# Two-slot buffering of the DMA-transpose path for the expert blocks: row and column buffers, gather slots and the order of work on ScalarE and GpSimd

A Trainium2 kernel in raw Bass, reviewed for correctness before it was run.

## The reference

~~~python
import numpy as np
import jax
import jax.numpy as jnp
def _softmax(x, axis=-1):
    return jax.nn.softmax(x, axis=axis)
def _gelu(x):
    return jax.nn.gelu(x, approximate=True)
def _silu(x):
    return jax.nn.silu(x)
def _sigmoid(x):
    return jax.nn.sigmoid(x)
def _layernorm(x, axis=-1, eps=1e-05):
    m = jnp.mean(x, axis=axis, keepdims=True)
    v = jnp.var(x, axis=axis, keepdims=True)
    return (x - m) / jnp.sqrt(v + eps)
def _scatter_add(tgt, idx, src, axis=0):
    return tgt.at[idx].add(src)
def _segment_sum(src, seg, n):
    return jax.ops.segment_sum(src, seg, n)
kernel_name = 'mk_adaln_ffn_d1_seqx_r4_1ecc4f'
def setup_inputs(seed: int=0):
    np.random.seed(seed)
    _w = jnp.asarray
    def _rec_inputs():
        import jax
        import jax.numpy as jnp
        _rk = jax.random.key(seed)
        x = 7.22e-05 + 1 * jax.random.normal(jax.random.fold_in(_rk, 1), (8, 256, 1024), jnp.float32)
        _lenS = 256 - jax.random.randint(jax.random.fold_in(_rk, 7), (8,), 0, max(1, 256 // 4) + 1, jnp.int32)
        _lenS2 = 256 - jax.random.randint(jax.random.fold_in(_rk, 8), (8,), 0, max(1, 256 // 4) + 1, jnp.int32)
        itok_B_2_6 = jax.random.randint(jax.random.fold_in(_rk, 11), (8,), 2, 7, jnp.int32)
        return (x, itok_B_2_6)
    x, itok_B_2_6 = _rec_inputs()
    def _L0_cond_setup():
        import jax, jax.numpy as jnp
        import numpy as np
        B, N, H, F = (4, 128, 1024, 2752)
        L, R, RANK = (1, 16, 16)
        SCALE = 0.5
        key = jax.random.key(seed)
        ks = jax.random.split(key, 12)
        nrm = lambda k, shape, fan: jax.random.normal(k, shape, jnp.float32) * fan ** (-0.5)
        inp = {'x': jax.random.normal(ks[0], (B, N, H), jnp.float32), 'W_gate': nrm(ks[1], (F, H), H), 'W_up': nrm(ks[2], (F, H), H), 'W_down': nrm(ks[3], (H, F), F), 'A_gate': nrm(ks[4], (L, R, RANK, H), H), 'B_gate': nrm(ks[5], (L, R, F, RANK), RANK), 'A_up': nrm(ks[6], (L, R, RANK, H), H), 'B_up': nrm(ks[7], (L, R, F, RANK), RANK), 'A_down': nrm(ks[8], (L, R, RANK, F), F), 'B_down': nrm(ks[9], (L, R, H, RANK), RANK), 'lora_indices': jax.random.randint(ks[10], (B,), 0, R), 'layer_idx': 0}
        return inp
    _L0_cond_all = _L0_cond_setup()
    _L0_cond_in = {k: v for k, v in _L0_cond_all.items() if k in ('W_gate', 'W_up', 'W_down', 'A_gate', 'B_gate', 'A_up', 'B_up', 'A_down', 'B_down')}
    del _L0_cond_all
    def _L0_ffn_setup():
        import jax, jax.numpy as jnp
        import numpy as np
        TOP_K = 2
        key = jax.random.key(seed)
        k0, k1, k2 = jax.random.split(key, 3)
        B, S, D, H, E = (4, 512, 1024, 1024, 8)
        sc = 1.0 / np.sqrt(D).astype(np.float32)
        x = jax.random.normal(k0, (B, S, D), dtype=jnp.float32)
        W_gate = jax.random.normal(k1, (D, E), dtype=jnp.float32) * sc
        b_gate = jnp.zeros((E,), dtype=jnp.float32)
        W_e = jax.random.normal(k2, (E, D, H), dtype=jnp.float32) * sc
        b_e = jnp.zeros((E, H), dtype=jnp.float32)
        return {'x': x, 'W_gate': W_gate, 'b_gate': b_gate, 'W_e': W_e, 'b_e': b_e}
    _L0_ffn_all = _L0_ffn_setup()
    _L0_ffn_in = {k: v for k, v in _L0_ffn_all.items() if k in ('W_gate', 'b_gate', 'W_e', 'b_e')}
    del _L0_ffn_all
    return {'x': x, 'itok_B_2_6': itok_B_2_6, 'L0_cond_W_gate': _L0_cond_in['W_gate'], 'L0_cond_W_up': _L0_cond_in['W_up'], 'L0_cond_W_down': _L0_cond_in['W_down'], 'L0_cond_A_gate': _L0_cond_in['A_gate'], 'L0_cond_B_gate': _L0_cond_in['B_gate'], 'L0_cond_A_up': _L0_cond_in['A_up'], 'L0_cond_B_up': _L0_cond_in['B_up'], 'L0_cond_A_down': _L0_cond_in['A_down'], 'L0_cond_B_down': _L0_cond_in['B_down'], 'L0_ffn_W_gate': _L0_ffn_in['W_gate'], 'L0_ffn_b_gate': _L0_ffn_in['b_gate'], 'L0_ffn_W_e': _L0_ffn_in['W_e'], 'L0_ffn_b_e': _L0_ffn_in['b_e']}
def reference(x, itok_B_2_6, L0_cond_W_gate, L0_cond_W_up, L0_cond_W_down, L0_cond_A_gate, L0_cond_B_gate, L0_cond_A_up, L0_cond_B_up, L0_cond_A_down, L0_cond_B_down, L0_ffn_W_gate, L0_ffn_b_gate, L0_ffn_W_e, L0_ffn_b_e):
    import jax
    import jax.numpy as jnp
    def _L0_cond_ref(x, W_gate, W_up, W_down, A_gate, B_gate, A_up, B_up, A_down, B_down, lora_indices, layer_idx):
        import jax, jax.numpy as jnp
        import numpy as np
        B, N, H, F = (4, 128, 1024, 2752)
        L, R, RANK = (1, 16, 16)
        SCALE = 0.5
        def lora_add(base, inp, A, B):
            Ab = A[layer_idx][lora_indices]
            Bb = B[layer_idx][lora_indices]
            t = jnp.einsum('bri,bni->bnr', Ab, inp)
            return base + jnp.einsum('bor,bnr->bno', Bb, t) * SCALE
        gate = lora_add(jnp.einsum('bnh,fh->bnf', x, W_gate), x, A_gate, B_gate)
        up = lora_add(jnp.einsum('bnh,fh->bnf', x, W_up), x, A_up, B_up)
        act = jax.nn.silu(gate) * up
        down = lora_add(jnp.einsum('bnf,hf->bnh', act, W_down), act, A_down, B_down)
        return down
    def _L0_ffn_ref(x, W_gate, b_gate, W_e, b_e):
        import jax, jax.numpy as jnp
        import numpy as np
        TOP_K = 2
        logits = x @ W_gate + b_gate
        _, top_idx = jax.lax.top_k(logits, TOP_K)
        y_all = jax.nn.relu(jnp.einsum('bsd,edh->bseh', x, W_e) + b_e)
        y = jnp.take_along_axis(y_all, top_idx[..., None], axis=2)
        return y.mean(axis=2)
    x = x + _L0_ffn_ref(_L0_cond_ref(x, L0_cond_W_gate, L0_cond_W_up, L0_cond_W_down, L0_cond_A_gate, L0_cond_B_gate, L0_cond_A_up, L0_cond_B_up, L0_cond_A_down, L0_cond_B_down, itok_B_2_6, 0), L0_ffn_W_gate, L0_ffn_b_gate, L0_ffn_W_e, L0_ffn_b_e)
    return x
_drawn_inputs = setup_inputs
def setup_inputs(seed=0):
    import zlib
    import numpy as np
    out = dict(_drawn_inputs(seed))
    spreads = {'L0_ffn_b_gate': (0.0, 0.1), 'L0_ffn_b_e': (0.0, 0.1)}
    factors = {}
    for name, (base, spread) in spreads.items():
        noise = np.random.default_rng([zlib.crc32(name.encode()), seed]).standard_normal(out[name].shape)
        drawn = base * np.exp(spread * noise) if base else spread * noise
        out[name] = jnp.asarray(drawn.astype(out[name].dtype))
    for name, factor in factors.items():
        out[name] = (out[name] * factor).astype(out[name].dtype)
    return out
~~~

## The kernel before

This version passed the check below.

Parts that the change does not touch are left out, as marked.

~~~python
from contextlib import ExitStack
import concourse.bass as bass
from concourse import mybir
F32 = mybir.dt.float32
F32R = mybir.dt.float32r
BF16 = mybir.dt.bfloat16
I32 = mybir.dt.int32
U32 = mybir.dt.uint32
U16 = mybir.dt.uint16
ALU = mybir.AluOpType
ACT = mybir.ActivationFunctionType
AX = mybir.AxisListType
T = 2048
H = 1024
F = 2752
NG = 2
NC = 22
NP = 21
NE = 8
ET = 12
NB = 41
TB = 4
RW = 3
OPS = 228
LO1 = 149
D0 = 150
NM = 39
STAGES = 7
FIRST_M = [0, 5, 11, 16, 21, 27, 33]
REM_M = {1: 10, 4: 26, 5: 32, 6: 38}
REM = {1: (0, 0), 4: (0, 1), 5: (1, 0), 6: (1, 1)}
WOP = [(0, 0), (0, 2), (1, 1), (1, 0), (0, 3), (1, 3), (1, 2)]
XO = {"B11": 0, "B21": 1, "T1": 2, "B22": 3, "T2": 4, "T3": 5, "T4": 6}
XORD = ["B11", "B21", "T1", "B22", "T2", "T3", "T4"]
X_FIRST = ["B11", "B21", "T1", "T2", "B22", "T3", "T4"]
OP_X = ["B11", "B21", "T1", "T2", "B22", "T3", "T4"]
# ... lines 37 to 50 left out
AT_POS = {pos(q, j): (q, j) for q in range(NP) for j in range(7)}
# ... lines 52 to 80 left out
def build(nc, xp, xn, wp, agu, bgu, bdn, itok, wgt, wgb, bg, we, be, cst_f, cst_i, ident_d, ut_d, out):
# ... lines 82 to 86 left out
    with ctx:
        def sb(name, shape, dt):
            return ctx.enter_context(nc.sbuf_tensor(name, shape, dt))
        def sem(name):
            return ctx.enter_context(nc.semaphore(name))
        R = sb("R", [128, 32768], F32R)
# ... lines 93 to 96 left out
        FT = sb("FT", [128, 20 * 512], F32)
        ytp = sb("ytp", [128, 1024], F32)
        brw = sb("brw", [128, 1024], F32)
        ident = sb("ident", [128, 128], F32)
        ut = sb("ut", [128, 256], BF16)
# ... lines 102 to 120 left out
        PS = ctx.enter_context(nc.psum_tensor("PS", [128, 8, 512], F32))
        def tile(i, n=1):
            return FT[:, i * 512:(i + n) * 512]
        S_T, E_T, SG_T, AT_T, SP_T, ST_T, JK_T = 0, 4, 7, 11, 15, 18, 19
        SET_C, SET_U, SET_E = SG_T, AT_T, SP_T
# ... lines 126 to 130 left out
        A_O, ACT_O, AD_O, TT_O, BT_O = 16384, 22528, 25600, 28672, 30720
# ... lines 132 to 147 left out
        TT = R[0:96, TT_O:TT_O + 2048].rearrange("p (w q n) -> p w q n", w=2, q=2)
# ... lines 149 to 186 left out
        s_z, s_e0, s_ev = sem("s_z"), sem("s_e0"), sem("s_ev")
        s_yst, s_y1, s_y2 = sem("s_yst"), sem("s_y1"), sem("s_y2")
        s_wb = [sem("s_wb0"), sem("s_wb1")]
        s_lm, s_L, s_yt = sem("s_lm"), sem("s_L"), sem("s_yt")
        s_lt, s_lc, s_lg = sem("s_lt"), sem("s_lc"), sem("s_lg")
        s_x0 = sem("s_x0")
        s_v = sem("s_v")
        s_m, s_oe = sem("s_m"), sem("s_oe")
        s_el = sem("s_el")
        s_rk = sem("s_rk")
        s_ep, s_ee = sem("s_ep"), sem("s_ee")
        s_ge = [sem("s_ge0"), sem("s_ge1")]
        s_pos, s_ob = sem("s_pos"), sem("s_ob")
        s_f, s_f0, s_f1 = sem("s_f"), sem("s_f0"), sem("s_f1")
        s_oh, s_pm, s_meta = sem("s_oh"), sem("s_pm"), sem("s_meta")
        s_bias, s_zc, s_ba = sem("s_bias"), sem("s_zc"), sem("s_ba")
        s_gd = [sem(f"s_gd{i}") for i in range(3)]
        s_tp, s_tc, s_tlo = sem("s_tp"), sem("s_tc"), sem("s_tlo")
        s_blk, s_zr, s_sc = sem("s_blk"), sem("s_zr"), sem("s_sc")
        s_de, s_dt, s_rc = sem("s_de"), sem("s_dt"), sem("s_rc")
        y_d = nc.dram_tensor("y_scratch", (T, H), F32).ap()
        act_d = nc.dram_tensor("act_scratch", (NG, STAGES, 5, 128, 2, 512), F32).ap()
        wt_d = nc.dram_tensor("wt_scratch", (4, 5, 128, 2, 512), F32).ap()
        ag_d = nc.dram_tensor("ag_scratch", (128, 4, 256), F32).ap()
        ad_d = nc.dram_tensor("ad_scratch", (NG, 128, 4, 352), F32).ap()
        xt_d = nc.dram_tensor("xt_scratch", (4, 2, 128, 2, 512), F32).ap()
        tok1 = cf[:, 0:16]
        io8 = cf[:, 16:24]
        thr = cf[:, 64:80]
        tri = cf[:, 80:208]
        io128 = cf[:, 208:336]
        io_b = io128[:, 0:NB]
        dump = cf[:, 336:337]
        cB = ci[:, 0:22]
        cD = ci[:, 22:24]
        AB = tile(SET_C, 4)
        sbuf2 = tile(SET_U, 4).rearrange("p (a n) -> p a n", a=4)
        ybuf = tile(0, 6).rearrange("p (a n) -> p a n", a=3)
        rows16 = brw[:, :].bitcast(U16)
        cols16 = tile(SET_E, 2).bitcast(U16).rearrange("p (c r) -> p c r", r=128)
        def pair(ap):
            return ap.rearrange("p (a n) -> p a n", a=2)
        def lo_of(g, n):
            return g * LO1 + n + 1
        def pe_op(g, n):
            return g * OPS + n + 1
        def pe_m(g, m):
            return g * OPS + D0 + 2 * m + 2
        def pe_a(j):
            g, jj = divmod(j, 35)
            return pe_m(g, FIRST_M[jj // 5] + jj % 5)
        def c_of(g, q, k):
            return g * 85 + 4 * q + k + 1
        def st_all(g):
            return 16 * 70 * (g + 1)
        def x_at(g, o, h):
            return g * 14 + 2 * (XORD if g else X_FIRST).index(o) + h + 1
        ev_base = {1: 0, 2: 4, 3: 8, 4: 12, 5: 16, 6: 20, 7: 24}
        def ev_of(g, s, i):
            return g * 28 + ev_base[s] + i + 1
        z_base = [0, 3, 7, 10, 13, 17, 21, 24]
        def wait_z(e, g, s, i):
            if s in (0, 2, 3, 6) and i == 3:
                e.wait_ge(s_pe, pe_m(g, FIRST_M[s] + 4))
            else:
                e.wait_ge(s_z, g * 28 + z_base[s] + i + 1)
        def bank(s, i):
            return (4 * min(s, 6) + i) % 7
        def b_after(n):
            g, i = divmod(n, 26)
            if i < NP:
                return s_pe, pe_op(g, pos(i, 6))
            if i == NP:
                return s_pe, pe_op(g, 149)
            return s_z, g * 28 + [7, 17, 21, 28][i - 22]
        block = ctx.enter_context(nc.Block())
        sp = Jobs()
        act = Jobs()
# ... lines 265 to 351 left out
        def mix_dst(r, o):
            if r < 10:
                return wt_d[o, r // 2, :, r % 2, :]
            return xt_d[o, (r - 10) // 2, :, (r - 10) % 2, :]
        AG0 = [FT[:, E_T * 512:E_T * 512 + 608], FT[:, E_T * 512 + 608:E_T * 512 + 1216], brw[:, 0:608], ytp[:, 0:608]]
        def store_first(e):
            e.wait_ge(s_ar, 64)
# ... lines 359 to 366 left out
        AS_FIRST, AS_HALF, AS_ALL = 64, 128, 192
        def load_ag(e):
            e.wait_ge(s_as, AS_ALL)
            e.wait_ge(s_bl, 48)
            e.dma_start(brw[:, :], ag_d.rearrange("p b n -> p (b n)")).then_inc(s_ag, 16)
        def load_ad(e, g):
            e.wait_ge(s_as, AS_ALL)
# ... lines 374 to 395 left out
        def y_rows(g, w, h, t0, t1):
            b = g * 1024 + w * 512
            return y_d[b + t0 * 128:b + t1 * 128, h * 512:(h + 1) * 512].rearrange("(t p) n -> p t n", p=128)
        def store_y(e, g, s, t0, t1):
            w, h = {1: (0, 0), 4: (0, 1), 6: (1, 0), 7: (1, 1)}[s]
            e.wait_ge(s_ev, ev_of(g, s, t1 - 1))
            base = {1: SET_C, 4: SET_C, 6: SET_E, 7: SET_U}[s]
            last = s_yst if g < NG - 1 or s < 6 else s_y2 if s == 6 else s_y1
            e.dma_start(y_rows(g, w, h, t0, t1),
# ... lines 405 to 438 left out
        MIX = [14 * (r // 2) + [24.8, 33.0][r % 2] for r in range(14)]
# ... lines 440 to 575 left out
        def gather_ag(e):
            e.wait_ge(s_idx, 3)
            for bi in range(4):
                e.indirect_dma_start(out=AG0[bi], out_offset=None, in_=agu,
                                     in_offset=ioa(idx_a[:, bi:bi + 1])).then_inc(s_ar, 16)
        def gather_row(e, r):
# ... lines 582 to 586 left out
            else:
                e.wait_ge(s_as, AS_HALF)
            e.indirect_dma_start(out=row_buf(r), out_offset=None, in_=agu,
                                 in_offset=ioa(idx_a[:, r:r + 1])).then_inc(s_rr, 16)
        def gather_b(e, g, p, w):
# ... lines 592 to 597 left out
            for j in range(2):
                e.indirect_dma_start(out=brw[0:96, j * 512:(j + 1) * 512], out_offset=None,
                                     in_=bgu.rearrange("(r a) n -> r (a n)", a=2),
                                     in_offset=ioa(idx_b[0:96, 4 * g + 2 * w + j, p:p + 1])).then_inc(s_br, 16)
        def gather_d(e, g, i):
            e.wait_ge(s_bl, g * 48 + 44 + i)
            w, h = divmod(i, 2)
            for j in range(2):
                e.indirect_dma_start(out=brw[0:96, j * 512:(j + 1) * 512], out_offset=None, in_=bdn,
                                     in_offset=ioa(idx_d[0:96, 4 * g + 2 * w + j, h:h + 1])).then_inc(s_br, 16)
        def b_val(g, p, t, w):
            return g * 48 + 4 * p + 2 * w + t + 1
        def d_lo(e, g, m):
            i = at["d", g, m]
            e.wait_ge(s_hi, g * (LO1 + 2 * NM) + LO1 + 2 * m + 2)
            n = op_m(g, m)
            e.tensor_tensor(slot2(n, 1), pair(raw_t(i)), slot2(n, 0), ALU.subtract).then_inc(s_lp, 1)
        for g in range(NG):
            for q in range(NP):
                if g or q >= 2:
                    pool.add(op(g, 0.5 if q == 1 else 7 * q - (6.5 if q else 4.6)), mix_w, g, q)
            for p in range(10):
                pool.add(op(g, 14 * p) + 16.9, mix_act, g, p)
            for m in range(NM):
                pool.add(op_m(g, m) - 3.5, d_lo, g, m)
            for p in range(11):
                for w in range(2):
                    if p == 0:
                        key = op(g, [0.45, 3.4][w] if g else [-1.0, 0.4][w])
                    else:
                        key = op(g, 14 * p + [-4.0, 0.45][w])
                    pool.add(key, gather_b, g, p, w)
            for i in range(4):
                pool.add(op_m(g, FIRST_M[[1, 4, 5, 6][i]]) - 1.5, gather_d, g, i)
        pool.add(-20, gather_ag)
        for r in range(4, 8):
            pool.add([3.2, 3.3, 11.6, 11.7][r - 4], gather_row, r)
        for r in range(14):
            pool.add(MIX[r], mix, r)
        RT = tile(18, 2)
        OR = tile(0, 4).bitcast(BF16).rearrange("p (q r) -> p q r", r=128)
        OB = FT[:, 15 * 512:15 * 512 + 32 * NB].bitcast(BF16).rearrange("p (s t a b) -> p s t a b", s=2, t=16, a=2)
        def block_hots(e):
            for s in range(2):
                e.wait_ge(s_pos, s + 1)
                e.tensor_tensor(OB[:, s, :, 1], OB[:, s, :, 0], tok1[:, 0:1].rearrange("p (t b) -> p t b", b=1)
                                .to_broadcast([128, 16, NB]), ALU.mult).then_inc(s_ob, 1)
                e.wait_ge(s_ob, 2 * s + 1)
                e.tensor_tensor(OB[:, s, :, 0], OB[:, s, :, 0], thr.rearrange("p (t b) -> p t b", b=1)
                                .to_broadcast([128, 16, NB]), ALU.mult).then_inc(s_ob, 1)
        def early_y(b):
            return brw[:, :] if b == 0 else ybuf[:, 2, :]
        def gather_y(e, b):
            if b < 2:
                e.wait_ge(s_ee, 3)
                e.wait_ge(s_yst, 16 * 6)
                if b == 0:
                    e.wait_ge(s_bl, 48 * NG)
                else:
                    e.wait_ge(s_al, 68)
                e.indirect_dma_start(out=early_y(b), out_offset=None, in_=y_d[0:128 * ET, :],
                                     in_offset=ioa(gidx[:, b:b + 1])).then_inc(s_ge[b], 16)
                return
            if b in (2, 3):
                e.wait_ge(s_pm, b - 1)
            if b == 2:
                e.wait_ge(s_tp, 2)
            if b in (5, 6):
                e.wait_ge(s_tp, b - 2)
            if b >= 7:
                e.wait_ge(s_de, b - 6)
            e.indirect_dma_start(out=ybuf[:, b % 3, :], out_offset=None, in_=y_d,
                                 in_offset=ioa(gidx[:, b:b + 1])).then_inc(s_gd[b % 3], 16)
        pool.add(op_m(1, 38), gather_y, 0)
        pool.add(op_m(1, 38) + 0.1, gather_y, 1)
        def y_lo(e, b):
            e.wait_ge(s_tc, b + 1)
            e.tensor_tensor(ring_t(b % 2, 1), ytp[:, :], ring_t(b % 2, 0), ALU.subtract).then_inc(s_tlo, 1)
        def add_bias(e, b):
            side, ready = 0, 16
            if b >= 2:
                side = e.value_load(meta[0:1, b:b + 1], min_val=0, max_val=1)
                ready = e.value_load(meta[0:1, 2 * NB + b:2 * NB + b + 1], min_val=16, max_val=16 * NE)
            e.wait_ge(s_zc, b + 1)
            e.wait_ge(s_bias, ready)
            z = sbuf2[:, 2 * (b % 2):2 * (b % 2) + 2, :].rearrange("p a n -> p (a n)")
            e.tensor_tensor(z, z, AB[:, bass.ds(e.snap(side * 1024), 1024)] if b >= 2 else AB[:, 0:1024], ALU.add).then_inc(s_ba, 1)
        def scatter(e, b):
            e.wait_ge(s_zr, b + 1)
            if b:
                e.wait_ge(s_sc, 16 * b)
            else:
                e.wait_ge(s_x0, 16 * 17)
            e.indirect_dma_start(out=out, out_offset=ioa(sidx[:, b:b + 1]),
                                 in_=sbuf2[:, 2 * (b % 2):2 * (b % 2) + 2, :].rearrange("p a n -> p (a n)"),
                                 in_offset=None, compute_op=ALU.add).then_inc(s_sc, 16)
        def hi_free(e, G, n=1):
            if G + n - 1 >= 6:
                e.wait_ge(s_pe, G + n - 1 - 6 + 1)
        def w_src(g, n):
            if n >= 147:
                return w_raw(g, 42, n - 147)
            q, j = AT_POS[n]
            if j in (0, 1, 6):
                return w_raw(g, 2 * q + (j == 6), int(j > 0))
            return tile(S_T + j - 2)
        def w_hi(e, g, n):
            q, j = AT_POS.get(n, (NP, 0))
            if n >= 147:
                arrived(e, at["w", g, 42])
# ... lines 708 to 713 left out
            hi_free(e, op(g, n))
            e.activation(slot(op(g, n), 0), w_src(g, n), ACT.Copy).then_inc(s_hi, 1)
        def w_lo(e, g, n):
            e.wait_ge(s_hi, g * (LO1 + 2 * NM) + n + 1)
            e.tensor_tensor(slot(op(g, n), 1), w_src(g, n), slot(op(g, n), 0), ALU.subtract).then_inc(s_lo, 1)
        def d_hi(e, g, m):
            i, n = at["d", g, m], op_m(g, m)
            arrived(e, i)
            hi_free(e, n, 2)
            e.activation(slot2(n, 0), pair(raw_t(i)), ACT.Copy).then_inc(s_hi, 2)
        def a_hi(e, j):
            g, jj = divmod(j, 35)
# ... lines 726 to 728 left out
            else:
                e.wait_ge(s_pe, pe_a(j - 3))
            e.activation(a_ring(j, 0), raw_a(j), ACT.Copy).then_inc(s_ah, 1)
        def a_lo(e, j):
            e.wait_ge(s_ah, j + 1)
# ... lines 734 to 739 left out
        def x_hi(e, g, o, h):
# ... lines 741 to 754 left out
            if g and o in XORD[4:]:
                e.wait_ge(s_z, 28)
            e.activation(xc(o, 0, 2 * h, 2), x_src(g, o, h), ACT.Copy).then_inc(s_xh, 1)
        def x_lo(e, g, o, h):
            e.wait_ge(s_xh, x_at(g, o, h))
# ... lines 760 to 799 left out
        def e_hi(e, k):
            i = at["e", 0, k]
            arrived(e, i)
            e.wait_ge(s_pe, pe_op(1, 149))
            e.activation(s_w_t(0, k, 0), raw_t(i), ACT.Copy).then_inc(s_xh, 1)
        def e_lo(e, k):
            i = at["e", 0, k]
            e.wait_ge(s_xh, 28 + k + 1)
            e.tensor_tensor(s_w_t(0, k, 1), raw_t(i), s_w_t(0, k, 0), ALU.subtract).then_inc(s_el, 1)
        def ag_raw(g, bi):
            v = brw[:, bi * 256:(bi + 1) * 256] if g else AG0[bi][:, 0:256]
            return v.rearrange("p (q m) -> p q m", m=16)
        def ag_hi(e, g):
# ... lines 813 to 819 left out
            for bi in range(4):
                e.activation(ag_t(bi)[:, :, 0:16], ag_raw(g, bi), ACT.Copy).then_inc(s_gh, 1)
        def ag_lo(e, g):
            for bi in range(4):
# ... lines 824 to 835 left out
        def ad_hi(e, g):
            e.wait_ge(s_dd, 2 * (g + 1))
            e.wait_ge(s_pe, pe_op(g, 146))
            for bi in range(4):
                e.activation(ad_t(bi)[:, :, 0:16], ad_raw(bi), ACT.Copy).then_inc(s_dh, 1)
        def ad_lo(e, g):
            for bi in range(4):
# ... lines 843 to 846 left out
        def b_raw(p, t):
            v = brw[0:96, :].rearrange("p (b r t m) -> p b r t m", b=2, r=2, t=2)
            return v[:, :, :, t, :] if p < 10 else v[:, :, t, :, :]
        def b_hi(e, g, p, t, w):
            e.wait_ge(s_br, 16 * (g * 52 + 2 * (2 * p + w) + 2))
            n = g * 26 + 2 * p + t
            if n >= 2:
                e.wait_ge(*b_after(n - 2))
            e.activation(b_part(n, w), b_raw(p, t), ACT.Copy).then_inc(s_bh, 1)
        def b_lo(e, g, p, t, w):
            e.wait_ge(s_bh, b_val(g, p, t, w))
            m = b_part(g * 26 + 2 * p + t, w)[32:64]
            e.tensor_tensor(m, b_raw(p, t)[32:64], m, ALU.subtract).then_inc(s_bl, 1)
        def bd_hi(e, g, i):
            e.wait_ge(s_br, 16 * (g * 52 + 44 + 2 * i + 2))
            e.wait_ge(*b_after(g * 26 + 20 + i))
            e.activation(b_t(i), brw[0:96, :], ACT.Copy).then_inc(s_bh, 1)
        def bd_lo(e, g, i):
            e.wait_ge(s_bh, g * 48 + 44 + i + 1)
            m = b_t(i)[32:64, :]
            e.tensor_tensor(m, brw[32:64, :], m, ALU.subtract).then_inc(s_bl, 1)
        def t1_hi(e, g, w):
            e.wait_ge(s_t1, 2 * g + w + 1)
            for q in range(2):
                for r in range(2):
                    e.activation(TT[32 * r:32 * r + 32, w, q, :], PS[32 * q:32 * q + 32, 6 + w, :], ACT.Copy,
                                 scale=0.5).then_inc(s_t1h, 1)
        def t1_lo(e, g, w):
# ... lines 875 to 878 left out
        def t2_hi(e, g, w):
            n = 2 * g + w
            e.wait_ge(s_t2, n + 1)
            for r in range(2):
                e.activation(TT[32 * r:32 * r + 32, w, 0, :], PS[0:32, 7, :], ACT.Copy,
                             scale=0.5).then_inc(s_t2h, 1)
        def t2_lo(e, g, w):
# ... lines 886 to 889 left out
        def e_copy(e, g, q, k):
# ... lines 891 to 900 left out
            elif q == 0 and k == 0:
                e.wait_ge(s_gl, 4)
                e.wait_ge(s_as, AS_FIRST)
            e.activation(tile(E_T + [0, 1, 2, 0][k]), PS[:, bk + [0, 2, 0, 0][k], :], ACT.Copy).then_inc(s_ec, 1)
        def c_tile(q, k):
            if q == 20:
# ... lines 907 to 942 left out
        def half_e(e, g):
            e.wait_ge(s_u1, g + 1)
            e.wait_ge(s_c, c_of(g, 20, 1))
            e.activation(tile(E_T + 2), PS[:, 4, :], ACT.Copy).then_inc(s_ec, 1)
        def half_c(e, g):
            e.wait_ge(s_pe, pe_op(g, 149))
            e.wait_ge(s_ec, g * 85 + 85)
            e.tensor_tensor(tile(SG_T + 3), tile(E_T + 2), PS[:, 5, :], ALU.add).then_inc(s_c, 1)
        def half_silu(e, g, w):
            if w == 0:
# ... lines 953 to 955 left out
                e.activation(tile(SG_T + 2)[0:64, :], PS[0:64, 4, :], ACT.Silu).then_inc(s_si, 1)
                e.activation(tile(AT_T + 2)[0:64, :], PS[64:128, 4, :], ACT.Copy).then_inc(s_u, 1)
            else:
                e.wait_ge(s_c, g * 85 + 85)
                e.activation(tile(AT_T + 3)[0:64, :], tile(SG_T + 3)[64:128, :], ACT.Copy).then_inc(s_u, 1)
                e.activation(tile(SG_T + 3)[0:64, :], tile(SG_T + 3)[0:64, :], ACT.Silu).then_inc(s_si, 1)
        def half_gated(e, g, w):
# ... lines 963 to 966 left out
        def rem_hi(e, g, n):
            e.wait_ge(s_mu, g * 44 + 40 + n + 1)
            w = n % 2
            if n < 2:
                e.activation(act20(0, w), tile(AT_T + w), ACT.Copy).then_inc(s_2h, 1)
            else:
                e.activation(act21(w)[0:64, :], tile(AT_T + 2 + w)[0:64, :], ACT.Copy).then_inc(s_2h, 1)
        def rem_lo(e, g, n):
            e.wait_ge(s_2h, 4 * g + n + 1)
# ... lines 976 to 981 left out
        def d_copy(e, g, i):
            wait_z(e, g, 0, i)
            if i == 0:
                e.wait_ge(s_dl, 4 * (g + 1))
                if g == 0:
                    e.wait_ge(s_cs, 64 * 14)
            e.activation(tile(SET_E + i), PS[:, bank(0, i), :], ACT.Copy).then_inc(s_e0, 1)
        def d_add(e, g, s, i):
            wait_z(e, g, s, i)
            src, dst = {1: (SET_E, SET_C), 2: (SET_E, SET_E), 3: (SET_E, SET_U), 4: (SET_U, SET_C),
                        5: (SET_E, SET_E), 6: (SET_E, SET_E), 7: (SET_U, SET_U)}[s]
            if s == 1:
                e.wait_ge(s_e0, 4 * g + i + 1)
# ... lines 995 to 1015 left out
        def lt_copy(e, m):
            e.wait_ge(s_lt, m + 1)
            e.wait_ge(s_lm, 192)
            if m >= 2:
                e.wait_ge(s_lg, m - 1)
            e.activation(ytp[:, (m % 2) * 512:(m % 2 + 1) * 512], PS[:, turn_bank(m), :], ACT.Copy).then_inc(s_lc, 1)
        def best(e, q, t, n):
            e.wait_ge(s_L, n)
# ... lines 1024 to 1030 left out
        L_DONE = [4, 8, 12, 18]
# ... lines 1032 to 1039 left out
        JK = [tile(6), tile(JK_T)]
# ... lines 1041 to 1166 left out
        for k in range(64):
            dve.add(l1_key(k), l_step1, k)
        dve.add(l1_key(63) + 0.01, l_sum, 1)
        dve.add(l1_key(63) + 0.02, choice, 1)
        for m in range(8):
            act.add(stage_end(1, 6) + [-1.5, -1.3, -1.0, -0.7, 0.3, 0.4, 0.5, 0.6][m], lt_copy, m)
        dve.add(stage_end(1, 6) + 1.2, l_add, 0)
        dve.add(stage_end(1, 6) + 1.21, l_add, 2)
        dve.add(stage_end(1, 6) + 1.22, choice, 3)
        for h in range(2):
            dve.add(-1.75 + 0.001 * h, x0_t1, h)
            dve.add(-0.8 + 0.001 * h, x0_t2, h)
            dve.add(1.2 + 0.001 * h, x0_t3, h)
            dve.add(2.2 + 0.001 * h, x0_t4, h)
        for q in range(2):
            for part in range(3):
                dve.add([[-1.5, 0.16, 1.16], [2.5, 2.51, 2.52]][q][part], mix_w0, q, part)
        for k in range(8):
            act.add(keys[at["e", 0, k]], e_hi, k)
            dve.add(keys[at["e", 0, k]] + 0.1, e_lo, k)
        def blk_hi(e, b):
            if b == 0:
                e.wait_ge(s_f, 1)
                e.activation(ring_t(0, 0)[:, 0:512], PS[:, 6, :], ACT.Copy).then_inc(s_f0, 1)
                e.wait_ge(s_tp, 1)
                e.activation(ring_t(0, 0)[:, 512:1024], PS[:, 7, :], ACT.Copy).then_inc(s_tc, 1)
                return
            e.wait_ge(s_tp, b + 1)
            if b >= 2:
                e.wait_ge(s_blk, b)
            tp = PS[:, 2 * (b % 2):2 * (b % 2) + 2, :].rearrange("p a n -> p (a n)")
            e.wait_ge(s_tlo, b)
            e.activation(ytp[:, :], tp, ACT.Copy)
            e.activation(ring_t(b % 2, 0), tp, ACT.Copy).then_inc(s_tc, 1)
        def halves(ap):
            return ap.bitcast(U16).rearrange("p (n h) -> p h n", h=2)
        def upper_lower(e, b):
            e.wait_ge(s_gd[b % 3], 16 * ((b - 2) // 3 + 1))
            h = halves(ybuf[:, b % 3, :])
            e.activation(rows16[:, 0:1024], h[:, 1, :], ACT.Copy)
            e.activation(rows16[:, 1024:2048], h[:, 0, :], ACT.Copy).then_inc(s_de, 1)
        def across(e, b):
            e.wait_ge(s_de, b - TB + 1)
            if b > TB:
                e.wait_ge(s_rc, b - TB)
            e.dma_start_transpose(out=cols16, in_=rows16).then_inc(s_dt, 16)
        def blk_hi16(e, b):
            e.wait_ge(s_dt, 16 * (b - TB + 1))
            e.wait_ge(s_tlo, b)
            h = halves(ytp[:, :])
            e.activation(h[:, 1, :], cols16[:, 0:8, :].rearrange("p k r -> p (k r)"), ACT.Copy)
            e.activation(h[:, 0, :], cols16[:, 8:16, :].rearrange("p k r -> p (k r)"), ACT.Copy).then_inc(s_rc, 1)
            e.wait_ge(s_blk, b)
            e.wait_ge(s_rc, b - TB + 1)
            e.activation(ring_t(b % 2, 0), ytp[:, :], ACT.Copy).then_inc(s_tc, 1)
        def blk_z(e, b):
            e.wait_ge(s_blk, b + 2)
            if b == 0:
                e.wait_ge(s_y1, 64)
            if b >= 2:
                e.wait_ge(s_sc, 16 * (b - 1))
            z = PS[:, 4 + 2 * (b % 2):6 + 2 * (b % 2), :]
            e.activation(sbuf2[:, 2 * (b % 2):2 * (b % 2) + 2, :], z, ACT.Copy).then_inc(s_zc, 1)
        def blk_out(e, b):
            y = sbuf2[:, 2 * (b % 2):2 * (b % 2) + 2, :]
            e.wait_ge(s_ba, b + 2)
            e.activation(y, y, ACT.Relu, scale=0.5).then_inc(s_zr, 1)
        def blocks_in_use(e):
            e.wait_ge(s_meta, 1)
            return e.value_load(meta[0:1, 3 * NB + 7:3 * NB + 8], min_val=32, max_val=NB)
        def when(e, used, b, fn, *args):
            if b < 32:
                fn(*args)
            elif b < NB:
                with e.If(used > b):
                    fn(*args)
        @block.gpsimd
        def _(e):
            e.memset(R[:, BT_O:BT_O + 32].bitcast(F32), 0.0).then_inc(s_init, 1)
            e.memset(R[:, BT_O + 32:BT_O + 64].bitcast(F32), 0.0).then_inc(s_ba, 1)
            pool.run(e)
            block_hots(e)
            y_lo(e, 1)
            gather_y(e, 2)
            add_bias(e, 0)
            gather_y(e, 3)
            scatter(e, 0)
            used = blocks_in_use(e)
            for b in range(1, NB):
                when(e, used, b + 1, y_lo, e, b + 1)
                when(e, used, b + 3, gather_y, e, b + 3)
                when(e, used, b, add_bias, e, b)
                when(e, used, b, scatter, e, b)
            e.wait_ge(s_sc, e.value_load(meta[0:1, 3 * NB + 6:3 * NB + 7], min_val=16 * 32, max_val=16 * NB))
        @block.scalar
        def _(e):
            act.run(e)
            blk_hi(e, 0)
            blk_hi(e, 1)
            blk_z(e, 0)
            blk_out(e, 0)
            used = blocks_in_use(e)
            for b in range(2, NB):
                when(e, used, b, blk_hi if b < TB else blk_hi16, e, b)
                if b + 1 >= TB:
                    when(e, used, b + 1, upper_lower, e, b + 1)
                when(e, used, b - 1, blk_z, e, b - 1)
                if b + 1 >= TB:
                    when(e, used, b + 1, across, e, b + 1)
                when(e, used, b - 1, blk_out, e, b - 1)
            when(e, used, NB - 1, blk_z, e, NB - 1)
            when(e, used, NB - 1, blk_out, e, NB - 1)
        def linker(e, n):
            n = [n]
            def link(ins):
                n[0] += 1
                ins.then_inc(s_v, 1)
                e.wait_ge(s_v, n[0])
            return link
        def adapter_rows(e):
            link = linker(e, 0)
            e.wait_ge(s_c0, 32)
            link(e.tensor_copy(loraf[:, :], lorai[:, :]))
            link(e.scalar_tensor_tensor(out=idx_a[:, :], in0=loraf[:, :], scalar=128.0,
                                        in1=ci[:, 24:25].to_broadcast([128, 8]), op0=ALU.mult, op1=ALU.add))
            l3 = loraf[:, :].rearrange("p (b o) -> p b o", o=1)
            link(e.scalar_tensor_tensor(out=idx_b[:, :, :], in0=l3.to_broadcast([128, 8, 11]), scalar=352.0,
                                        in1=cB.rearrange("p (c o) -> p o c", o=2)[:, 0:1, :].to_broadcast([128, 8, 11]),
                                        op0=ALU.mult, op1=ALU.add))
            link(e.tensor_scalar(idx_b[:, :, :], idx_b[:, :, :], 1, None, ALU.logical_shift_right))
            e.scalar_tensor_tensor(out=idx_d[:, :, :], in0=l3.to_broadcast([128, 8, 2]), scalar=32.0,
                                   in1=cD.rearrange("p (o c) -> p o c", o=1).to_broadcast([128, 8, 2]),
                                   op0=ALU.mult, op1=ALU.add).then_inc(s_idx, 3)
        dve.add(-50, adapter_rows)
        EP = PS[:, 7, :]
        e_or = AB[:, 1024:1792].bitcast(BF16).rearrange("p (t r) -> p t r", r=128)
        e_ob = AB[:, 1792:1816].bitcast(BF16).rearrange("p (t a b) -> p t a b", t=ET, a=2)
        e_before = AB[:, 1820:1834]
        e_rank = AB[:, 1834:1846]
        e_pm = AB[:, 1846:1860]
        short = loraf[:, 0:1]
        def rows_of(e, link, pm_a, pm_b, pm, lo, hi, done):
            n = hi - lo
            link(e.tensor_copy(pm[:, 0:n], pm_a))
            link(e.tensor_tensor(pm[:, 0:n], pm[:, 0:n], pm_b, ALU.add))
            e.tensor_scalar(gidx[:, lo:hi], pm[:, 0:n], -1.0, 0.0, ALU.add, ALU.max).then_inc(done, 1)
            link(e.tensor_scalar(pm[:, n:2 * n], pm[:, 0:n], 0.0, dump, ALU.is_equal, ALU.mult))
            e.scalar_tensor_tensor(out=sidx[:, lo:hi], in0=pm[:, 0:n], scalar=-1.0, in1=pm[:, n:2 * n],
                                   op0=ALU.add, op1=ALU.add).then_inc(done, 1)
        def early_hots(e):
# ... lines 1317 to 1323 left out
            link(e.tensor_scalar(short, e_before[:, ET:ET + 1], -1.0, 256.0, ALU.mult, ALU.add))
            link(e.tensor_scalar(short, short, 0.0, None, ALU.max))
            link(e.tensor_tensor(e_rank, e_before[:, 0:ET], EP[:, 16:16 + ET], ALU.add))
            link(e.scalar_tensor_tensor(out=e_rank, in0=msk[:, 0:ET, 0], scalar=-4096.0, in1=e_rank,
                                        op0=ALU.mult, op1=ALU.add))
            with nc.allow_low_precision(reason="whole numbers under 2^13"):
                link(e.tensor_scalar(posi[:, 0, 0:ET], e_rank, 4096.0, None, ALU.add))
            e.tensor_scalar(posi[:, 1, 0:ET], posi[:, 0, 0:ET], 7, None, ALU.logical_shift_right)
            link(e.tensor_scalar(posi[:, 2, 0:ET], posi[:, 0, 0:ET], 127, None, ALU.bitwise_and))
            for a in range(2):
                link(e.tensor_tensor(e_ob[:, :, a], io_b[:, 0:2].rearrange("p (o b) -> p o b", o=1).to_broadcast([128, ET, 2]),
# ... lines 1335 to 1343 left out
        E_LINKS = 4 + 1 + ET + 5 + 1 + 2 + 1
# ... lines 1345 to 1350 left out
        def _(e):
# ... lines 1352 to 1378 left out
            link(e.scalar_tensor_tensor(out=R2, in0=bc(cbx.rearrange("p (o e) -> p o e", o=1), [128, 16, 8]),
                                        scalar=128.0, in1=rk[:, 0:16, :], op0=ALU.mult, op1=ALU.add))
            link(e.tensor_scalar(R2[:, ET:16, 0], R2[:, ET:16, 0], short, None, ALU.add))
            at_row = RT[:, 0:256].rearrange("p (s t e) -> p s t e", s=2, e=8)
            link(e.tensor_tensor(at_row, oh[:, :, :, :], bc(R2.rearrange("p (o t) e -> p o t e", o=1), [128, 2, 16, 8]),
                                 ALU.mult))
            with nc.allow_low_precision(reason="whole numbers under 2^13"):
                link(e.tensor_reduce(posi[:, 0, :].rearrange("p (s t) -> p s t", s=2), at_row, AX.X, ALU.add))
            e.tensor_scalar(posi[:, 1, :], posi[:, 0, :], 7, None, ALU.logical_shift_right)
            link(e.tensor_scalar(posi[:, 2, :], posi[:, 0, :], 127, None, ALU.bitwise_and))
            e.wait_ge(s_al, 70)
            for q in range(0, 32, 8):
# ... lines 1391 to 1401 left out
            link(e.tensor_reduce(eb, cm2, AX.X, ALU.add))
            link(e.tensor_scalar(eb, eb, 7.0, None, ALU.min))
            link(e.tensor_copy(meta[:, 2 * NB:3 * NB], eb))
            link(e.tensor_scalar(meta[:, 0:NB], meta[:, 2 * NB:3 * NB], 1, None, ALU.bitwise_and))
            link(e.tensor_scalar(meta[:, 2 * NB:3 * NB], eb, 16.0, 16.0, ALU.mult, ALU.add))
            link(e.tensor_scalar(meta[:, NB:2 * NB], eb, 8.0, 8.0, ALU.mult, ALU.add))
            link(e.tensor_scalar(meta[:, 3 * NB + 6:3 * NB + 7], cb[:, 7:8], 16.0, None, ALU.mult))
            link(e.tensor_copy(meta[:, 3 * NB + 7:3 * NB + 8], cb[:, 7:8]))
            e.wait_ge(s_y1, 64)
            e.tensor_scalar(meta[:, 3 * NB:3 * NB + 6], cb[:, 0:6], 1.0, None, ALU.add).then_inc(s_meta, 1)
            e.wait_ge(s_rk, 2)
            rows_of(e, link, PS[:, 1, 2:NB], PS[:, 1, NB + 2:2 * NB], RT[:, 577:655], 2, NB, s_pm)
# ... lines 1414 to 1423 left out
        def _(e):
# ... lines 1425 to 1428 left out
            def main1(g, n, x, bank, start, stop=False):
                G = op(g, n)
# ... lines 1431 to 1562 left out
            def piece(g, s, kp):
                m_, j = FIRST_M[s] + kp, 35 * g + 5 * s + kp
                G = op_m(g, m_)
# ... lines 1566 to 1589 left out
            def rem(g, s, i):
                w = REM[s][0]
                G = op_m(g, REM_M[s])
# ... lines 1593 to 1638 left out
            def turn2(m):
# ... lines 1640 to 1644 left out
                if m == 5:
                    e.wait_ge(s_ev, ev_of(1, 7, 0))
                src = tile((SET_U if h else SET_E) + i)
                for k in range(4):
                    t = e.transpose(PS[:, turn_bank(m), k * 128:(k + 1) * 128], src[:, k * 128:(k + 1) * 128], ident[:, :])
# ... lines 1650 to 1711 left out
            def turn(b):
# ... lines 1713 to 1715 left out
                else:
                    e.wait_ge(s_gd[b % 3], 16 * ((b - 2) // 3 + 1))
                    e.wait_ge(s_tc, b - 1)
                    src = ybuf[:, b % 3, :]
                if b == 0:
                    e.wait_ge(s_ev, 28 * NG)
                    e.wait_ge(s_L, 13)
                bank_ = 2 * (b % 2) if b else 6
                for k in range(8):
# ... lines 1725 to 1728 left out
                    if b == 0 and k == 3:
                        m.then_inc(s_f, 1)
                m.then_inc(s_tp, 1)
            def ranks():
                e.wait_ge(s_m, 4)
# ... lines 1734 to 1750 left out
            def one(b):
# ... lines 1752 to 1779 left out
                products(range(mid))
                if b + 1 < TB:
                    turn(b + 1)
                if b == 0:
# ... lines 1784 to 1789 left out
            one(1)
            used = blocks_in_use(e)
            for b in range(2, NB):
                when(e, used, b, one, b)
def tables():
    import numpy as np
    p = np.arange(128)
    cf = np.zeros((128, 352), np.float32)
    cf[:, 0:16] = 128 * np.arange(16) + p[:, None] + 1
    cf[:, 16:24] = np.arange(8)
    cf[:, 64:80] = 128 * np.arange(16)
    e = np.arange(8)
    cf[:, 80:144] = (e[None, :] <= e[:, None]).reshape(-1)
    cf[:, 144:208] = (e[None, :] < e[:, None]).reshape(-1)
    cf[:, 208:336] = np.arange(128)
    cf[:, 336] = 2049 + p
    ci = np.zeros((128, 32), np.float32)
    ci[:, 0:22] = ((p % 16) * 22)[:, None] + np.arange(22)
    ci[:, 22:24] = ((p % 16) * 2)[:, None] + np.arange(2)
    ci[:, 24] = p
    ut = np.concatenate([(p[:, None] < p[None, :]), np.ones((128, 128), bool)], 1)
    return cf, ci, np.eye(128, dtype=np.float32), ut
def kernel(**inputs):
# ... lines 1813 to 1817 left out
    A = {k: np.asarray(v) for k, v in inputs.items()}
# ... lines 1819 to 1852 left out
    args = [nc.dram_tensor(f"in_{k}", v.shape, mb.dt.from_np(v.dtype), kind="ExternalInput").ap()
            for k, v in arrays.items()]
    out = nc.dram_tensor("out_0", (T + 128, H), mb.dt.float32, kind="ExternalOutput").ap()
# ... lines 1856 to 1859 left out
~~~

## The change

The last phase gathers token rows block by block, splits each fp32 row into 16-bit halves, transposes them with a crossbar DMA and rebuilds the transposed block for the expert matmuls. The change gives the halves and the transposed result two buffers each, `rows16[b % 2]` and `cols16[b % 2]`, and reduces the gather target from block 4 onward to two slots so the third can serve as a row buffer. ScalarE now splits and transposes two blocks ahead instead of one, and GpSimd gathers four ahead instead of three. This moves the latency of the gather and of the transpose off the path between blocks.

~~~diff
--- before.py
+++ after.py
@@ -221,10 +221,10 @@
         cD = ci[:, 22:24]
         AB = tile(SET_C, 4)
         sbuf2 = tile(SET_U, 4).rearrange("p (a n) -> p a n", a=4)
         ybuf = tile(0, 6).rearrange("p (a n) -> p a n", a=3)
-        rows16 = brw[:, :].bitcast(U16)
-        cols16 = tile(SET_E, 2).bitcast(U16).rearrange("p (c r) -> p c r", r=128)
+        rows16 = [brw[:, :].bitcast(U16), tile(4, 2).bitcast(U16)]
+        cols16 = [tile(t, 2).bitcast(U16).rearrange("p (c r) -> p c r", r=128) for t in (SET_E, SET_E + 2)]
         def pair(ap):
             return ap.rearrange("p (a n) -> p a n", a=2)
         def lo_of(g, n):
             return g * LO1 + n + 1
@@ -644,8 +644,10 @@
                                 .to_broadcast([128, 16, NB]), ALU.mult).then_inc(s_ob, 1)
                 e.wait_ge(s_ob, 2 * s + 1)
                 e.tensor_tensor(OB[:, s, :, 0], OB[:, s, :, 0], thr.rearrange("p (t b) -> p t b", b=1)
                                 .to_broadcast([128, 16, NB]), ALU.mult).then_inc(s_ob, 1)
+        def y_at(b):
+            return b % 3 if b < TB else (b + 1) % 2
         def early_y(b):
             return brw[:, :] if b == 0 else ybuf[:, 2, :]
         def gather_y(e, b):
             if b < 2:
@@ -661,13 +663,13 @@
             if b in (2, 3):
                 e.wait_ge(s_pm, b - 1)
             if b == 2:
                 e.wait_ge(s_tp, 2)
-            if b in (5, 6):
-                e.wait_ge(s_tp, b - 2)
-            if b >= 7:
-                e.wait_ge(s_de, b - 6)
-            e.indirect_dma_start(out=ybuf[:, b % 3, :], out_offset=None, in_=y_d,
+            if b == 5:
+                e.wait_ge(s_tp, 4)
+            if b >= 6:
+                e.wait_ge(s_de, b - 5)
+            e.indirect_dma_start(out=ybuf[:, y_at(b), :], out_offset=None, in_=y_d,
                                  in_offset=ioa(gidx[:, b:b + 1])).then_inc(s_gd[b % 3], 16)
         pool.add(op_m(1, 38), gather_y, 0)
         pool.add(op_m(1, 38) + 0.1, gather_y, 1)
         def y_lo(e, b):
@@ -1201,22 +1203,24 @@
         def halves(ap):
             return ap.bitcast(U16).rearrange("p (n h) -> p h n", h=2)
         def upper_lower(e, b):
             e.wait_ge(s_gd[b % 3], 16 * ((b - 2) // 3 + 1))
-            h = halves(ybuf[:, b % 3, :])
-            e.activation(rows16[:, 0:1024], h[:, 1, :], ACT.Copy)
-            e.activation(rows16[:, 1024:2048], h[:, 0, :], ACT.Copy).then_inc(s_de, 1)
+            if b >= TB + 2:
+                e.wait_ge(s_dt, 16 * (b - 2 - TB + 1))
+            h = halves(ybuf[:, y_at(b), :])
+            e.activation(rows16[b % 2][:, 0:1024], h[:, 1, :], ACT.Copy)
+            e.activation(rows16[b % 2][:, 1024:2048], h[:, 0, :], ACT.Copy).then_inc(s_de, 1)
         def across(e, b):
             e.wait_ge(s_de, b - TB + 1)
-            if b > TB:
-                e.wait_ge(s_rc, b - TB)
-            e.dma_start_transpose(out=cols16, in_=rows16).then_inc(s_dt, 16)
+            if b >= TB + 2:
+                e.wait_ge(s_rc, b - 2 - TB + 1)
+            e.dma_start_transpose(out=cols16[b % 2], in_=rows16[b % 2]).then_inc(s_dt, 16)
         def blk_hi16(e, b):
             e.wait_ge(s_dt, 16 * (b - TB + 1))
             e.wait_ge(s_tlo, b)
             h = halves(ytp[:, :])
-            e.activation(h[:, 1, :], cols16[:, 0:8, :].rearrange("p k r -> p (k r)"), ACT.Copy)
-            e.activation(h[:, 0, :], cols16[:, 8:16, :].rearrange("p k r -> p (k r)"), ACT.Copy).then_inc(s_rc, 1)
+            e.activation(h[:, 1, :], cols16[b % 2][:, 0:8, :].rearrange("p k r -> p (k r)"), ACT.Copy)
+            e.activation(h[:, 0, :], cols16[b % 2][:, 8:16, :].rearrange("p k r -> p (k r)"), ACT.Copy).then_inc(s_rc, 1)
             e.wait_ge(s_blk, b)
             e.wait_ge(s_rc, b - TB + 1)
             e.activation(ring_t(b % 2, 0), ytp[:, :], ACT.Copy).then_inc(s_tc, 1)
         def blk_z(e, b):
@@ -1253,9 +1257,12 @@
             scatter(e, 0)
             used = blocks_in_use(e)
             for b in range(1, NB):
                 when(e, used, b + 1, y_lo, e, b + 1)
-                when(e, used, b + 3, gather_y, e, b + 3)
+                if b <= 2:
+                    gather_y(e, b + 3)
+                if b >= 2:
+                    when(e, used, b + 4, gather_y, e, b + 4)
                 when(e, used, b, add_bias, e, b)
                 when(e, used, b, scatter, e, b)
             e.wait_ge(s_sc, e.value_load(meta[0:1, 3 * NB + 6:3 * NB + 7], min_val=16 * 32, max_val=16 * NB))
         @block.scalar
@@ -1267,13 +1274,13 @@
             blk_out(e, 0)
             used = blocks_in_use(e)
             for b in range(2, NB):
                 when(e, used, b, blk_hi if b < TB else blk_hi16, e, b)
-                if b + 1 >= TB:
-                    when(e, used, b + 1, upper_lower, e, b + 1)
+                if b + 2 >= TB:
+                    when(e, used, b + 2, upper_lower, e, b + 2)
                 when(e, used, b - 1, blk_z, e, b - 1)
-                if b + 1 >= TB:
-                    when(e, used, b + 1, across, e, b + 1)
+                if b + 2 >= TB:
+                    when(e, used, b + 2, across, e, b + 2)
                 when(e, used, b - 1, blk_out, e, b - 1)
             when(e, used, NB - 1, blk_z, e, NB - 1)
             when(e, used, NB - 1, blk_out, e, NB - 1)
         def linker(e, n):
~~~

## The check

The check is the build for the chip, then a run in the instruction-level simulator with its race detector on. The run must end, and the outputs must be finite and agree with the reference within bounds. The ways it can end:

A. it passes
B. a data race: two accesses to the same memory (SBUF, PSUM or DRAM) that nothing orders, a PSUM bank conflict among them
C. a semaphore race: a wait that different increments can meet, or an increment or clear that is not ordered with a wait and can change what the wait sees
D. deadlock or hang: instructions wait on each other for ever, whether the build finds the cycle, the simulator stops, or the run times out
E. NaN or inf turns up in an output or on the way
F. wrong values: finite, but they differ from the reference by more than the check allows
G. a read of memory that was never written or still holds another tile's data, or an access out of bounds
H. the build refuses the kernel: no space, an operand or instruction that the hardware rules do not allow, or a check of the builder such as low-precision accumulation
I. the chip stops the program with an error

## The review, before the run

**Space.** `ybuf` is tiles 0 to 5. `rows16[1]` is tiles 4 and 5, which is `ybuf` slot 2. `cols16[0]` is tiles 15 and 16, and `cols16[1]` is tiles 17 and 18.

**Gather slots.** `y_at` gives block 2 slot 2, block 3 slot 0, block 4 slot 1, block 5 slot 0, block 6 slot 1.
- Block 5 overwrites what `turn(3)` read and waits `s_tp` 4. Safe.
- From block 6 the wait is `s_de >= b - 5`. `upper_lower(b-2)` raises `s_de` to b-5, and it is the previous reader of the slot. Safe.
- `turn` still reads `ybuf[:, b % 3, :]`, but only for b < TB, where `y_at` agrees.
- GpSimd issues 4 at trip 1, 5 and 6 at trip 2, then b+4. Each block is gathered once, under the same `used` test as its readers.

**`s_gd`.** Gathers b and b+3 share one semaphore. Gather 6 follows `s_tp` 4, so PE has already passed its wait for gather 3. Gather 7 needs `s_de` 2, after the wait for gather 4. Later ones follow the same way. Safe.

**`rows16[1]` against slot 2.** `upper_lower(5)` waits for gather 5, which waited `s_tp` 4, so `turn(2)` has finished reading. Safe.

**`cols16[1]` against `OB` and `RT`.** `OB` reaches 288 columns into tile 17, and `at_row` lies in tile 18. ScalarE passes `s_meta` before the first transpose, and gather 5 follows `s_pm` 2. The `RT[:, 577:655]` used after `s_meta` is in tile 19. Safe, as far as the visible lines show.

**`cols16` reuse.** `across(b)` waits `s_rc >= b - 5`, which is `blk_hi16(b-2)`, the last reader of that slot. Safe.

**Deadlock.** At ScalarE trip b, `upper_lower(b+2)` needs gather b+2, issued at GpSimd trip b-2. `add_bias(b)` needs `blk_z(b)` at ScalarE trip b+1, which needs nothing later from GpSimd. No cycle found.

**`s_dt`, the least trusted place.** Before, `across(b)` waited `s_rc >= b - TB`, so `blk_hi16(b-1)` had already waited for transpose b-1. One transpose was in flight, and every multiple of 16 had a single meaning. Now the order on ScalarE is:
- trip 2: `across(4)`, with no `s_rc` wait;
- trip 3: `upper_lower(5)`, which has no `s_dt` wait because 5 < TB + 2, then `across(5)`, also with no `s_rc` wait;
- trip 4: `blk_hi16(4)` waits `s_dt >= 16`.

Nothing between the issue of `across(4)` and that of `across(5)` waits on `s_dt`. Both add 16 to the same semaphore, so increments of transpose 5 can help meet the 16 meant for transpose 4.

This repeats in steady state. `across(b+2)` is issued at trip b knowing only that transpose b landed. `blk_hi16(b+1)` then waits 16*(b-2) while b+1 and b+2 may both be in flight. The wait in `upper_lower`, `e.wait_ge(s_dt, 16 * (b - 2 - TB + 1))`, has the same target as the `blk_hi16` wait earlier in its trip and repairs nothing.

The Trainium skill's page "DMA: Bandwidth & Descriptors" says DMAs of one issuing engine do not complete in FIFO order, and that two in flight need a semaphore each. The kernel follows this elsewhere: `s_ge` has two semaphores and `s_gd` three. The buffers were doubled here and `s_dt` was not. Behind the early wait lie reads of unfinished `cols16` and rewriting of `rows16` still being read, but the ambiguous wait comes first. The repair is two semaphores indexed by `b % 2`, each waited at 16*((b-TB)//2+1).

The one escape is a race detector that treats transposes on one queue as finishing in order. In plain timing transpose 4 would land well before transpose 5 is issued, so wrong values are unlikely.

**Transposes together.** Both are issued from ScalarE, one descriptor stream, so crossbar corruption between streams does not apply.

**Numerics, shapes.** The same copies and the same shapes on new addresses.

Chances: A 24%, B 7%, C 61%, D 3%, E 1%, F 2%, G 1%, H 1%, I 0%.

Forecast: C

## The result

The version failed with a semaphore race.

~~~text
SemaphoreRace: Activation (I-7227) waits for semaphore $206 s_dt >= 16, which can be met by Activation (I-7208) (incremented it to 16) and also by Activation (I-7223) (incremented it to 32): on hardware the wait may pass after either.
~~~

## The repair

A later version passed the same check. Against the failing version:

~~~diff
--- before.py
+++ after.py
@@ -197,19 +197,20 @@
         s_ep, s_ee = sem("s_ep"), sem("s_ee")
         s_ge = [sem("s_ge0"), sem("s_ge1")]
         s_pos, s_ob = sem("s_pos"), sem("s_ob")
         s_f, s_f0, s_f1 = sem("s_f"), sem("s_f0"), sem("s_f1")
         s_oh, s_pm, s_meta = sem("s_oh"), sem("s_pm"), sem("s_meta")
         s_bias, s_zc, s_ba = sem("s_bias"), sem("s_zc"), sem("s_ba")
         s_gd = [sem(f"s_gd{i}") for i in range(3)]
         s_tp, s_tc, s_tlo = sem("s_tp"), sem("s_tc"), sem("s_tlo")
         s_blk, s_zr, s_sc = sem("s_blk"), sem("s_zr"), sem("s_sc")
-        s_de, s_dt, s_rc = sem("s_de"), sem("s_dt"), sem("s_rc")
+        s_de, s_rc = sem("s_de"), sem("s_rc")
+        s_dt = [sem("s_dt0"), sem("s_dt1")]
         y_d = nc.dram_tensor("y_scratch", (T, H), F32).ap()
         act_d = nc.dram_tensor("act_scratch", (NG, STAGES, 5, 128, 2, 512), F32).ap()
         wt_d = nc.dram_tensor("wt_scratch", (4, 5, 128, 2, 512), F32).ap()
         ag_d = nc.dram_tensor("ag_scratch", (128, 4, 256), F32).ap()
         ad_d = nc.dram_tensor("ad_scratch", (NG, 128, 4, 352), F32).ap()
         xt_d = nc.dram_tensor("xt_scratch", (4, 2, 128, 2, 512), F32).ap()
         tok1 = cf[:, 0:16]
         io8 = cf[:, 16:24]
         thr = cf[:, 64:80]
@@ -1199,29 +1200,29 @@
             tp = PS[:, 2 * (b % 2):2 * (b % 2) + 2, :].rearrange("p a n -> p (a n)")
             e.wait_ge(s_tlo, b)
             e.activation(ytp[:, :], tp, ACT.Copy)
             e.activation(ring_t(b % 2, 0), tp, ACT.Copy).then_inc(s_tc, 1)
         def halves(ap):
             return ap.bitcast(U16).rearrange("p (n h) -> p h n", h=2)
         def upper_lower(e, b):
             e.wait_ge(s_gd[b % 3], 16 * ((b - 2) // 3 + 1))
             if b >= TB + 2:
-                e.wait_ge(s_dt, 16 * (b - 2 - TB + 1))
+                e.wait_ge(s_dt[b % 2], 16 * ((b - TB) // 2))
             h = halves(ybuf[:, y_at(b), :])
             e.activation(rows16[b % 2][:, 0:1024], h[:, 1, :], ACT.Copy)
             e.activation(rows16[b % 2][:, 1024:2048], h[:, 0, :], ACT.Copy).then_inc(s_de, 1)
         def across(e, b):
             e.wait_ge(s_de, b - TB + 1)
             if b >= TB + 2:
                 e.wait_ge(s_rc, b - 2 - TB + 1)
-            e.dma_start_transpose(out=cols16[b % 2], in_=rows16[b % 2]).then_inc(s_dt, 16)
+            e.dma_start_transpose(out=cols16[b % 2], in_=rows16[b % 2]).then_inc(s_dt[b % 2], 16)
         def blk_hi16(e, b):
-            e.wait_ge(s_dt, 16 * (b - TB + 1))
+            e.wait_ge(s_dt[b % 2], 16 * ((b - TB) // 2 + 1))
             e.wait_ge(s_tlo, b)
             h = halves(ytp[:, :])
             e.activation(h[:, 1, :], cols16[b % 2][:, 0:8, :].rearrange("p k r -> p (k r)"), ACT.Copy)
             e.activation(h[:, 0, :], cols16[b % 2][:, 8:16, :].rearrange("p k r -> p (k r)"), ACT.Copy).then_inc(s_rc, 1)
             e.wait_ge(s_blk, b)
             e.wait_ge(s_rc, b - TB + 1)
             e.activation(ring_t(b % 2, 0), ytp[:, :], ACT.Copy).then_inc(s_tc, 1)
         def blk_z(e, b):
             e.wait_ge(s_blk, b + 2)
~~~

## Why

**The fault.** The version before had one transpose in flight. `across(b)` waited `s_rc >= b - TB`, so `blk_hi16(b-1)` had already passed its own `s_dt` wait. The change gave the buffers two slots and relaxed that wait to `if b >= TB + 2:` with `e.wait_ge(s_rc, b - 2 - TB + 1)`. It also moved `across` one block further ahead. Two transposes may now be in flight, yet both still end in `.then_inc(s_dt, 16)` on one semaphore.

**Order on ScalarE, with TB = 4.**
- Trip 2 issues `across(4)`, which takes `s_dt` to 16.
- Trip 3 runs `upper_lower(5)` and `across(5)`. For b = 5 both new `if b >= TB + 2:` tests are false, so neither `s_dt` nor `s_rc` is waited for. This transpose takes `s_dt` to 32.
- Trip 4 starts with `blk_hi16(4)`, which waits `16 * (4 - 4 + 1)` = 16.

No `s_dt` wait stands between the first issue and the third step. Increments of either transpose can therefore help to meet the 16. The tool says this: the wait `s_dt >= 16` can be met by I-7208, "incremented it to 16", and by I-7223, "incremented it to 32". These are the first and second increments of `s_dt`, so `across(4)` and `across(5)`.

One other wait has the value 16, in `upper_lower(6)`. It stands later in trip 4, after the whole of `blk_hi16(4)`. I-7227 comes only four numbers after I-7223, which fits the earlier wait. The message does not name the function, and the cause is the same for both.

The overlap also recurs in steady state. `across(b+2)` is issued in trip b knowing only that transpose b landed, and `blk_hi16(b+1)` next waits for transpose b+1.

**The repair.** `s_dt` becomes a list of two semaphores. `across` increments `s_dt[b % 2]`, and the two waits use the same index with halved counts.
- Even blocks: `blk_hi16(4)` waits `s_dt[0]` 16 and `blk_hi16(6)` waits 32. `upper_lower(6)` waits `16 * ((6 - 4) // 2)` = 16, the end of transpose 4.
- Odd blocks: `blk_hi16(5)` waits `s_dt[1]` 16 and `blk_hi16(7)` waits 32. `upper_lower(7)` waits 16, the end of transpose 5.

The next increment of a given semaphore comes from `across(b+2)`. It is issued in trip b, after the wait of `blk_hi16(b)`, and it also waits for that block's `s_rc`. Each multiple of 16 is thus met by one transpose only.

This cures the fault and does not merely quiet the check: at most one transpose is in flight per semaphore, and the two-deep overlap stays. Every line of the diff belongs to it. The buffers, `y_at`, the gather order and the ScalarE loop are unchanged, and that version passed.

**Not settled.** Only one report of the failed run is printed. Whether the early wait would have given stale `cols16` data in that run is not shown. Going back to one transpose at a time, with the old `s_rc` wait and the old place of `across` on ScalarE together, should also remove the ambiguity, at the cost of the overlap (not run). The old wait alone, in the new order, would hang: `across(5)` in trip 3 would wait for the `s_rc` increment of `blk_hi16(4)`, which comes in trip 4 on the same engine.

## On a chip

It could do harm. The Trainium skill's page "DMA: Bandwidth & Descriptors" says that with two DMAs in flight on one semaphore, the later one's early engine completions can fill the count before the earlier has fully landed; `blk_hi16(4)` would then read stale parts of `cols16[0]` and give wrong values without an error. The page reports stale data from this in one test program; how often it would happen here, with the second transpose issued a trip later, is not shown.

## The review in hindsight

The forecast was right. The deciding step was to ask, once the buffers were doubled, which semaphore counts the DMAs that fill them: "The buffers were doubled here and `s_dt` was not." It then put `across(4)`, `across(5)` and `blk_hi16(4)` in ScalarE order and found no `s_dt` wait between the two issues. The tool named exactly that wait value and those two increments.

The escape it allowed, a detector that takes transposes of one queue as finishing in order, did not hold.

Two small flaws remain. The repair is worded as "each waited at 16*((b-TB)//2+1)", which suits `blk_hi16`. In `upper_lower(b)` the transpose waited for is b-2, so its count is `16 * ((b - TB) // 2)`; the other count would wait there for `across(b)`, issued later in the same trip. Also, "issued at GpSimd trip b-2" does not fit blocks 4 and 5, which are gathered in trips 1 and 2; the deadlock conclusion is unaffected.

## What to carry to other kernels

When a change lets a second DMA be issued before the first has been waited for, count the semaphores as well as the buffers. Each slot that is waited for on its own while another, issued before the first has been waited for, is in flight needs its own semaphore, because a DMA's increments come from up to 16 engines that finish independently and a cumulative count cannot tell two such DMAs apart. Check the first trips by hand, since guards such as `if b >= TB + 2:` skip the wait there, and recompute every wait count when a semaphore is split.
